# A change to a kernel

A Trainium2 kernel in raw Bass. Each change is traced through the code before it is run; then its result is given, and at the end why.

## The inputs

From the reference program:

~~~python
kernel_name = 'mk_seq_preln_d1_jaxref_r8_008e20'
~~~

The reference program's inputs, by name, type and shape:

~~~text
L0_attn_x: float32 [32, 256, 128]
L0_attn_W_in: float32 [512, 128]
L0_attn_conv_w: float32 [256, 1, 4]
L0_attn_conv_b: float32 [256]
L0_attn_W_gate: float32 [96, 256]
L0_attn_W_delta: float32 [256, 64]
L0_attn_delta_bias: float32 [256]
L0_attn_A_log: float32 [256, 16]
L0_attn_D: float32 [256]
L0_attn_W_out: float32 [128, 256]
L0_ffn_gate_w: float32 [8, 128]
L0_ffn_w_gate: float32 [8, 128, 176]
L0_ffn_w_up: float32 [8, 128, 176]
L0_ffn_w_down: float32 [8, 176, 128]
L0_ffn_sw_gate: float32 [128, 352]
L0_ffn_sw_up: float32 [128, 352]
L0_ffn_sw_down: float32 [352, 128]
~~~

## The kernel

This version passes the check below. Parts that the changes do not touch are left out, as marked.

~~~python
from contextlib import ExitStack
import concourse.bass as bass
from concourse import mybir
ALU = mybir.AluOpType
ACT = mybir.ActivationFunctionType
AX = mybir.AxisListType
F32 = mybir.dt.float32
F32R = mybir.dt.float32r
P = 128
SEQS, T, DIM = 32, 256, 128
HIDDEN, STATES, RANK, TAPS = 256, 16, 64, 4
HALVES = HIDDEN // P
TILES = T // P
GS = 4
CB = P // GS
JB = P // CB
SG = STATES // GS
GROUPS = HALVES * SG
GATES = RANK + 2 * STATES
EXPERTS, WIDTH, SHARED = 8, 176, 352
ROUTED = EXPERTS * WIDTH
FEATURES = ROUTED + SHARED
RCHUNKS = ROUTED // P
CHUNKS = -(-FEATURES // P)
# ... lines 25 to 27 left out
COMBS = -(-RCHUNKS // 2)
PARTS = 2
PRODUCTS = ((0, 0), (1, 0), (0, 1))
EPS = 1e-5
# ... lines 32 to 39 stand in the diff
    return list(range(2 * i, min(2 * i + 2, RCHUNKS)))
def build(nc, x, W_in, conv_w, conv_b, W_gate, W_delta, delta_bias, A_log, Dskip, W_out,
          gate_w, w_gate, w_up, w_down, sw_gate, sw_up, sw_down, out):
    with ExitStack() as ctx:
        def sb(name, shape, dt=F32):
            return ctx.enter_context(nc.sbuf_tensor(name, shape, dt))
        def sem(name):
            return ctx.enter_context(nc.semaphore(name))
# ... lines 48 to 61 left out
        gate_staged = state[:].rearrange("p b j t -> p (b j t)")[:, 0:FEATURES]
        up_staged = read[:].rearrange("p b j t -> p (b j t)")[:, 0:FEATURES]
        taps = sb("taps", [P, HALVES, TAPS])
        conv_bias = sb("conv_bias", [P, HALVES])
        delta_b = sb("delta_b", [P, HALVES])
# ... lines 67 to 74 left out
        wout = sb("wout", [P, HALVES, DIM])
        router = sb("router", [DIM, EXPERTS])
        ffn_gate = [sb(f"ffn_gate{i}", [DIM, FEATURES], F32R) for i in range(PARTS)]
# ... lines 78 to 83 stand in the diff
        x_in = [sb(f"x_in{i}", [P, TILES, DIM]) for i in range(RX)]
        stats1 = sb("stats1", [P, TILES, 6])
        stats2 = sb("stats2", [P, TILES, 6])
        mean_var = sb("mean_var", [P, 2 * TILES, 2])
# ... lines 88 to 91 left out
        xn = sb("xn", [P, TILES, DIM])
        xnT_parts = [sb(f"xnT_part{i}", [DIM, TAPS - 1 + T], F32R) for i in range(PARTS)]
        u = [sb(f"u{i}", [P, HALVES, T]) for i in range(2)]
# ... lines 95 to 100 stand in the diff
        inject = sb("inject", [P, RI, JB, T])
        y_gated = sb("y_gated", [P, HALVES, T])
        x1 = [sb(f"x1_{i}", [P, TILES, DIM]) for i in range(2)]
        xn2 = sb("xn2", [P, TILES, DIM])
        xn2T_parts = [[sb(f"xn2T{b}_part{i}", [DIM, T], F32R) for i in range(PARTS)] for b in range(2)]
        logit = sb("logit", [P, TILES, EXPERTS])
        ahead = sb("ahead", [P, TILES * EXPERTS, 2, EXPERTS])
        top = sb("top", [P, TILES])
        shifted = sb("shifted", [P, TILES, EXPERTS])
# ... lines 110 to 116 left out
        result = [sb(f"result{i}", [P, TILES, DIM]) for i in range(2)]
        decay_ps = ctx.enter_context(nc.psum_tensor("decay_ps", [P, 2, JB, T], F32))
        banks = [ctx.enter_context(nc.psum_tensor(f"work{i}_ps", [P, 512], F32)) for i in range(3)]
# ... lines 120 to 139 stand in the diff
        consts = sem("consts")
        ffn_loaded = sem("ffn_loaded")
        ffn_high = sem("ffn_high")
        ffn_ready = sem("ffn_ready")
        prep = sem("prep")
        prep_a = sem("prep_a")
        turned = sem("turned")
        weights_ready = sem("weights_ready")
        decay_zero = sem("decay_zero")
        x_loaded = [sem(f"x_loaded{i}") for i in range(RX)]
        stats_done = sem("stats_done")
        ln1_var = sem("ln1_var")
        ln2_var = sem("ln2_var")
        ln_small = sem("ln_small")
# ... lines 154 to 156 left out
        ln2_done = sem("ln2_done")
        xnT_mm = sem("xnT_mm")
        xnT_high = sem("xnT_high")
        xnT_low = sem("xnT_low")
# ... lines 161 to 163 left out
        gate_done = sem("gate_done")
        g_mm = sem("g_mm")
        g_done = sem("g_done")
# ... lines 167 to 169 left out
        z_mm = sem("z_mm")
# ... lines 171 to 180 stand in the diff
        decay_done = sem("decay_done")
# ... lines 182 to 185 left out
        y_taken = sem("y_taken")
        proj_mm = sem("proj_mm")
        x1_done = sem("x1_done")
        xn2T_mm = sem("xn2T_mm")
        xn2T_high = sem("xn2T_high")
        xn2T_low = sem("xn2T_low")
        logit_mm = sem("logit_mm")
        rank_steps = sem("rank_steps")
        tied_done = sem("tied_done")
        rank_done = sem("rank_done")
        shifted_done = sem("shifted_done")
# ... lines 197 to 203 left out
        h_done = sem("h_done")
        cb_mm = sem("cb_mm")
        hc_done = sem("hc_done")
        down_mm = sem("down_mm")
        result_done = sem("result_done")
# ... lines 209 to 235 left out
        def count(value):
            return max(value, 0)
        def steps(body):
            for k in range(-2, SEQS + 3):
                body(k, lambda lag, k=k: 0 <= k + lag < SEQS)
# ... lines 241 to 247 stand in the diff
        def _(sp):
# ... lines 249 to 341 left out
        def _(act):
# ... lines 343 to 355 left out
            def body(k, on):
                f = k - 2
                def silu(m):
                    r, at = rows(ORDER[m]), CHUNKS * f + m
                    act.wait_ge(gu_mm, at + 1)
                    act.wait_ge(h_done, count(at - 2))
                    act.activation(g_silu[m % 3][0:r, :], banks[BANK[m]][0:r, 0:T], ACT.Silu).then_inc(silu_done, 1)
                def decays(n, q):
                    half, g = divmod(q, SG)
                    at = GROUPS * n + q
                    act.wait_ge(rep_in[half], 16 * JB * (n + 1))
                    act.wait_ge(state_done, count(at - 1))
                    for j in range(JB):
                        col = (g * HALVES + half) * JB + j
                        last = act.activation(decay_ps[:, at % 2, j, 1:T], rep[n % 2][:, half * JB + j, 0, 1:T], ACT.Exp,
                                              scale=neg_a[:, col:col + 1])
                    last.then_inc(decay_done, 1)
                if on(1) or on(-2):
                    act.preload_act_table_set("silu_and_others")
                if on(1):
                    n = k + 1
                    act.wait_ge(conv_mm, n + 1)
                    act.wait_ge(sum_done, count(GROUPS * (n - 2) + SG + 1))
                    for half in range(HALVES):
                        last = act.activation(u[n % 2][:, half, :], conv_ps[:, half * T:(half + 1) * T], ACT.Silu,
                                              bias=conv_bias[:, half:half + 1])
# ... lines 382 to 387 stand in the diff
                    act.wait_ge(bc_out, 16 * n)
# ... lines 389 to 398 stand in the diff
                    act.copy(ffn_up[0][:], up_staged).then_inc(ffn_high, 1)
                if on(1) or on(0) or on(-2):
                    act.preload_act_table_set("exp_and_others")
                if on(-2):
                    act.wait_ge(shifted_done, f + 1)
                    act.activation(expd[:], shifted[:], ACT.Exp).then_inc(expd_done, 1)
                if on(0):
                    decays(k, 2)
# ... lines 407 to 433 stand in the diff
                    if on(-1):
# ... lines 435 to 457 stand in the diff
                    act.wait_ge(gate_mm, n + 1)
                    act.wait_ge(y_taken, count(HALVES * (n - 1)))
                    act.activation(gate[n % 2][:].rearrange("p c t -> p (c t)"), gate_ps[:],
# ... lines 461 to 471 stand in the diff
                    act.wait_ge(xnT_mm, n)
                    for j in range(TILES):
                        last = act.activation(xn[:, j, :], x_in[n % RX][:, j, :], ACT.Identity, scale=rstd[:, j:j + 1],
                                              bias=shift[:, j:j + 1])
                    last.then_inc(ln1_done, 1)
                if on(-1):
                    n = k - 1
                    act.wait_ge(ln_shift, k + 3)
                    act.wait_ge(xn2T_mm, n)
                    for j in range(TILES):
                        last = act.activation(xn2[:, j, :], x1[n % 2][:, j, :], ACT.Identity,
# ... lines 483 to 490 stand in the diff
                    act.wait_ge(gate_mm, n)
                    act.copy(xnT_parts[0][:, TAPS - 1:], xnT_ps).then_inc(xnT_high, 1)
                if on(-1):
                    n = k - 1
                    act.wait_ge(xn2T_mm, n + 1)
# ... lines 496 to 502 left out
        def _(dve):
            for part in xnT_parts:
                dve.memset(part[:, 0:TAPS - 1].bitcast(F32), 0.0).then_inc(prep, 1)
# ... lines 506 to 511 stand in the diff
                    dve.tensor_scalar(wconv_rows[:, half, tap, :], win_rows[:, half, :],
# ... lines 513 to 518 stand in the diff
                                turned_ps[:, half, :]).then_inc(weights_ready, 1)
            dve.wait_ge(prep_a, 1)
            dve.tensor_copy(router[:], banks[0][:, 0:EXPERTS]).then_inc(weights_ready, 1)
            dve.tensor_copy(conv_bias[:], turned_vectors[:, 0:HALVES]).then_inc(weights_ready, 1)
            dve.tensor_copy(delta_b[:], turned_vectors[:, HALVES:2 * HALVES]).then_inc(weights_ready, 1)
# ... lines 524 to 537 left out
            def body(k, on):
                f = k - 2
                def scan(q):
                    at = GROUPS * k + q
                    dve.wait_ge(decay_done, at + 1)
                    dve.wait_ge(inject_done, at + 1)
                    dve.wait_ge(read_done, count(at - RS + 1))
                    dve.tensor_tensor_scan(state[:, at % RS].rearrange("p j t -> p (j t)"),
                                           decay_ps[:, at % 2].rearrange("p j t -> p (j t)"),
                                           inject[:, at % RI].rearrange("p j t -> p (j t)"), 0.0,
                                           ALU.mult, ALU.add).then_inc(state_done, 1)
                def gated_up(m):
                    r, at = rows(ORDER[m]), CHUNKS * f + m
                    dve.wait_ge(silu_done, at + 1)
                    dve.wait_ge(down_mm, count(at - CHUNKS + 1))
                    dve.tensor_tensor(features[0:r, ORDER[m], :], g_silu[m % 3][0:r, :], banks[BANK[m]][0:r, T:2 * T],
                                      ALU.mult).then_inc(h_done, 1)
                def weigh(i):
                    chunks = comb_chunks(i)
                    to = features[:, chunks[0]:chunks[-1] + 1, :].rearrange("p c t -> p (c t)")
                    dve.wait_ge(cb_mm, COMBS * f + i + 1)
                    dve.wait_ge(h_done, CHUNKS * f + NSH + chunks[-1] + 1)
                    dve.tensor_tensor(to, to, banks[COMB_BANK[i]][:, 0:len(chunks) * T], ALU.mult).then_inc(hc_done, 1)
                def take_y(n, half):
                    dve.wait_ge(sum_done, GROUPS * n + SG * (half + 1))
# ... lines 563 to 650 stand in the diff
                                      ALU.add).then_inc(rank_done, 1)
                    dve.wait_ge(expd_done, f + 1)
                    dve.tensor_reduce(total[:], expd[:], AX.X, ALU.add).then_inc(comb_steps, 1)
                    dve.wait_ge(rank_done, f + 1)
                    dve.scalar_tensor_tensor(out=picked[:].rearrange("p j e -> p (j e)"), in0=rank_ps, scalar=1.5,
                                             in1=expd[:].rearrange("p j e -> p (j e)"), op0=ALU.is_lt,
# ... lines 657 to 665 stand in the diff
                    dve.scalar_tensor_tensor(out=comb_ps, in0=picked[:], scalar=SCALE,
                                             in1=inv_ps.unsqueeze(2).broadcast_to([P, TILES, EXPERTS]), op0=ALU.mult,
                                             op1=ALU.mult).then_inc(comb_steps, 1)
                    dve.wait_ge(comb_steps, 6 * f + 6)
                    dve.wait_ge(combT_mm, f)
                    dve.tensor_copy(comb_parts[:, :, 0:EXPERTS], comb_ps).then_inc(comb_split, 1)
                    dve.wait_ge(comb_split, 2 * f + 1)
# ... lines 673 to 724 stand in the diff
                    pe.transpose(turned_ps[:, half, tap * P:(tap + 1) * P], wconv_rows[:, half, tap, :], ident[:])
                pe.transpose(turned_ps[:, 2, cols], win_rows[:, HALVES + half, :], ident[:])
                pe.transpose(turned_ps[:, 2, (2 + half) * P:(3 + half) * P], wout_rows[:, cols], ident[:])
                pe.transpose(turned_ps[:, 3, half * P:half * P + GATES], wgate_rows[:, cols],
# ... lines 729 to 735 left out
            def body(k, on):
                f = k - 2
                def sum_states(n, q):
                    half, g = divmod(q, SG)
                    at = GROUPS * n + q
                    if g == 0:
                        pe.matmul(y_ps, skip[:, half, :], u[n % 2][:, half, :], start=True, stop=False,
                                  skip_group_check=True)
                    pe.wait_ge(read_done, at + 1)
                    for j in range(JB):
                        last = pe.matmul(y_ps[j * CB:(j + 1) * CB, :], sum_sel[:], read[:, at % RR, j, :],
                                         start=False, stop=(g == SG - 1), skip_group_check=True)
                    last.then_inc(sum_done, 1)
                def gate_up(m, n):
                    chunk, r, bank = ORDER[m], rows(ORDER[m]), banks[BANK[m]]
                    for side, weights in enumerate((ffn_gate, ffn_up)):
                        for w, d in PRODUCTS:
                            last = pe.matmul(bank[0:r, side * T:(side + 1) * T],
                                             weights[w][:, chunk * P:chunk * P + r], xn2T_parts[n % 2][d][:],
                                             start=(w + d == 0), stop=(d == 1))
                    last.then_inc(gu_mm, 1)
                def taken(m):
                    return CHUNKS * f + m + 1
                def spread_comb(i):
                    pe.wait_ge(combT_done, f + 1)
                    for at, chunk in enumerate(comb_chunks(i)):
                        last = pe.matmul(banks[COMB_BANK[i]][:, at * T:(at + 1) * T], csel[:, chunk * P:(chunk + 1) * P],
                                         combT[:], start=True, stop=True)
                    last.then_inc(cb_mm, 1)
                def down(m):
# ... lines 766 to 771 left out
                    for j in range(TILES):
                        last = pe.matmul(down_ps[:, j * DIM:(j + 1) * DIM], features[0:r, chunk, j * P:(j + 1) * P],
# ... lines 774 to 776 left out
                if on(1):
                    n = k + 1
                    pe.wait_ge(u_done, n + 1)
                    for half in range(HALVES):
# ... lines 781 to 824 stand in the diff
                    pe.wait_ge(comb_split, 2 * f + 2)
# ... lines 826 to 836 stand in the diff
                    if on(1):
                        pe.wait_ge(dd_done, k + 2)
# ... lines 839 to 855 stand in the diff
                                             xnT_parts[d][:, TAPS - 1:], start=(w + d == 0), stop=(d == 1))
                    last.then_inc(gate_mm, 1)
                if on(0):
# ... lines 859 to 867 stand in the diff
                        pe.wait_ge(result_done, f)
# ... lines 869 to 920 stand in the diff
                            if d == 1:
                                pe.wait_ge(xnT_low, n + 1)
                            for tap in range(TAPS):
                                last = pe.matmul(conv_ps[:, half * T:(half + 1) * T], wconv[w][:, half, tap, :],
# ... lines 925 to 948 stand in the diff
        'L0_ffn_w_up', 'L0_ffn_w_down', 'L0_ffn_sw_gate', 'L0_ffn_sw_up', 'L0_ffn_sw_down']
# ... lines 950 to 964 left out
~~~

## The check

Each version is built for the chip and then run in the instruction-level simulator with its race detector on. The run must end, and the outputs must be finite and agree with the reference within bounds. A version can fail by a data race, a semaphore race, a deadlock, NaN or inf, wrong values, a read of memory that it has not written, or a refusal by the build. The simulator fills memory that was never written with NaN and refuses most reads of bytes that still belong to an earlier tile.

## Change 1, to the kernel above

~~~diff
--- before.py
+++ after.py
@@ -32,8 +32,9 @@
 SCALE = 2.5
 LOW = 32
 RX, RI, RS, RR = 5, 4, 3, 3
-BANK = [2, 0, 2, 1, 0, 0, 1, 2, 0, 1, 2, 0, 1, 2]
-COMB_BANK = [0, 2, 0, 2, 0, 2]
+BANK = [0, 2, 1, 0, 2, 1, 0, 2, 0, 2, 1, 0, 2, 1]
+EARLY = 8
+COMB_BANK = [2, 0, 2, 0, 2, 0]
 def rows(chunk):
     return P if chunk < CHUNKS - 1 else LAST
 def comb_chunks(i):
@@ -78,6 +79,8 @@
         ffn_up = [sb(f"ffn_up{i}", [DIM, FEATURES], F32R) for i in range(PARTS)]
         ffn_down = sb("ffn_down", [P, CHUNKS, DIM])
         ident = sb("ident", [P, P])
+        neg_ident = sb("neg_ident", [P, P])
+        neg_one = sb("neg_one", [P, 1])
         sum_sel = sb("sum_sel", [P, CB])
         before = sb("before", [P, EXPERTS, EXPERTS])
         csel = sb("csel", [LOW + EXPERTS, ROUTED], F32R)
@@ -95,6 +98,8 @@
         gate = [sb(f"gate{i}", [P, HALVES, T]) for i in range(2)]
         g_sb = sb("g_sb", [GATES, T])
         z_e = sb("z_e", [P, HALVES, T])
+        z_w = sb("z_w", [P, HALVES, T])
+        z_kept = sb("z_kept", [P, HALVES, T])
         z_relu = sb("z_relu", [P, HALVES, T])
         dd = sb("dd", [P, HALVES, 2, T])
         bc = [sb(f"bc{i}", [P, 2, SG, T]) for i in range(2)]
@@ -120,20 +125,21 @@
         acc_ps = ctx.enter_context(nc.psum_tensor("acc_ps", [P, 512], F32))
         y_ps = acc_ps[:, 0:T]
         down_ps = acc_ps[:, T:2 * T]
-        conv_ps = banks[0]
-        g_ps = banks[0][0:GATES, 0:T]
-        xn2T_ps = banks[0][:, 0:T]
-        gate_ps = banks[1]
-        combT_ps = banks[1][0:LOW + EXPERTS, 0:T]
-        proj_ps = banks[2][:, 0:TILES * DIM]
-        z_ps = banks[2][:].rearrange("p (c t) -> p c t", c=HALVES)
-        xnT_ps = banks[2][:, 0:T]
-        logit_ps = banks[1][:, 0:16].rearrange("p (j e) -> p j e", j=TILES)
-        rank_ps = banks[1][:, 16:32]
-        picked_sum_ps = banks[1][:, 32:34]
-        inv_ps = banks[1][:, 34:36]
-        comb_ps = banks[1][:, 48:64].rearrange("p (j e) -> p j e", j=TILES)
-        equal_ps = banks[1][:, 128:256]
+        z_ps = banks[0][:].rearrange("p (c t) -> p c t", c=HALVES)
+        gate_ps = banks[0]
+        conv_ps = banks[1]
+        g_ps = banks[1][0:GATES, 0:T]
+        proj_ps = banks[1][:, 0:TILES * DIM]
+        delta_ps = banks[1][:].rearrange("p (c t) -> p c t", c=HALVES)
+        xnT_ps = banks[1][:, 0:T]
+        xn2T_ps = banks[1][:, 0:T]
+        combT_ps = banks[2][0:LOW + EXPERTS, 0:T]
+        logit_ps = banks[2][:, 0:16].rearrange("p (j e) -> p j e", j=TILES)
+        rank_ps = banks[2][:, 16:32]
+        picked_sum_ps = banks[2][:, 32:34]
+        inv_ps = banks[2][:, 34:36]
+        comb_ps = banks[2][:, 48:64].rearrange("p (j e) -> p j e", j=TILES)
+        equal_ps = banks[2][:, 128:256]
         bc_dram = nc.dram_tensor("bc_rows", (GS, 2, SG, T), F32).ap()
         w_loaded = sem("w_loaded")
         ident_steps = sem("ident_steps")
@@ -171,10 +177,10 @@
         z_abs_done = sem("z_abs_done")
         z_exp_done = sem("z_exp_done")
         z_one_done = sem("z_one_done")
-        z_lost_done = sem("z_lost_done")
+        z_relu_done = sem("z_relu_done")
+        z_kept_done = sem("z_kept_done")
         z_log_done = sem("z_log_done")
-        z_sum_done = sem("z_sum_done")
-        delta_done = sem("delta_done")
+        delta_mm = sem("delta_mm")
         du_done = sem("du_done")
         dd_done = sem("dd_done")
         rep_in = [sem(f"rep_in{i}") for i in range(HALVES)]
@@ -241,7 +247,7 @@
         turned_ps = decay_ps[:].rearrange("p w (g h) t -> p (w g) (h t)", h=2)
         turned_vectors = banks[0][:, 16:16 + 3 * HALVES]
         turned_a = banks[0][:, 32:32 + HALVES * JB * SG]
-        HIGH_STEPS = 4 * HALVES + 6 + HALVES
+        HIGH_STEPS = 4 * HALVES + 7 + HALVES
         WEIGHT_STEPS = HIGH_STEPS + 3 * HALVES
         block = ctx.enter_context(nc.Block())
         @block.sync
@@ -382,6 +388,7 @@
                     last.then_inc(u_done, 1)
                 if on(-2):
                     silu(0)
+                    silu(1)
                 if on(1):
                     n = k + 1
                     act.wait_ge(g_mm, n + 1)
@@ -389,10 +396,8 @@
                     act.wait_ge(z_mm, n)
                     act.copy(g_sb[:], g_ps).then_inc(g_done, 1)
                 if on(-2):
-                    silu(1)
-                    silu(2)
-                    silu(3)
-                    silu(4)
+                    for m in range(2, EARLY):
+                        silu(m)
                 if on(1) and not on(0):
                     act.wait_ge(ffn_loaded, 16 * len(ffn_loads))
                     act.copy(ffn_gate[0][:], gate_staged).then_inc(ffn_high, 1)
@@ -407,27 +412,33 @@
                 if on(1):
                     n = k + 1
                     act.wait_ge(z_mm, n + 1)
-                    act.wait_ge(delta_done, n)
+                    act.wait_ge(delta_mm, n)
                     for half in range(HALVES):
                         last = act.activation(z_e[:, half, :], z_ps[:, half, :], ACT.Abs, bias=delta_b[:, half:half + 1])
                     last.then_inc(z_abs_done, 1)
                     for half in range(HALVES):
-                        act.activation(z_relu[:, half, :], z_ps[:, half, :], ACT.Relu, bias=delta_b[:, half:half + 1])
+                        last = act.activation(z_relu[:, half, :], z_ps[:, half, :], ACT.Relu,
+                                              bias=delta_b[:, half:half + 1])
+                    last.then_inc(z_relu_done, 1)
                     act.wait_ge(z_abs_done, n + 1)
                     act.activation(z_e[:], z_e[:], ACT.Exp, scale=-1.0).then_inc(z_exp_done, 1)
                     act.wait_ge(z_exp_done, n + 1)
-                    act.activation(z_ps, z_e[:], ACT.Identity, bias=1.0).then_inc(z_one_done, 1)
-                if on(0):
-                    decays(k, 3)
+                    act.activation(z_w[:], z_e[:], ACT.Identity, bias=1.0).then_inc(z_one_done, 1)
+                    act.wait_ge(z_one_done, n + 1)
+                    act.activation(z_kept[:], z_w[:], ACT.Identity, bias=neg_one[:, 0:1]).then_inc(z_kept_done, 1)
                 if on(-2):
                     act.wait_ge(combT_mm, f + 1)
                     act.wait_ge(cb_mm, COMBS * f)
                     act.copy(combT[:], combT_ps).then_inc(combT_done, 1)
                 if on(0):
+                    decays(k, 3)
                     decays(k, 4)
-                    decays(k, 5)
+                if on(2) or on(-1) or on(1):
+                    act.preload_act_table_set("natural_log")
+                if on(1):
+                    n = k + 1
+                    act.activation(z_w[:], z_w[:], ACT.Ln).then_inc(z_log_done, 1)
                 if on(2) or on(-1):
-                    act.preload_act_table_set("natural_log")
                     act.wait_ge(ln_shift, k + 2)
                     if on(2):
                         act.wait_ge(ln1_var, TILES * (k + 3))
@@ -435,23 +446,19 @@
                         act.wait_ge(ln2_var, TILES * k)
                     act.activation(log_var[:], mean_var[:, :, 1], ACT.Ln, bias=eps[:, 0:1]).then_inc(ln_small, 1)
                     act.activation(neg_mean[:], mean_var[:, :, 0], ACT.Copy, scale=-1.0).then_inc(ln_small, 1)
-                if on(1):
-                    n = k + 1
-                    act.wait_ge(z_lost_done, n + 1)
-                    act.activation(z_ps, z_ps, ACT.Ln).then_inc(z_log_done, 1)
                 if on(1) or on(-2):
                     act.preload_act_table_set("silu_and_others")
                 if on(-2):
-                    silu(5)
-                    silu(6)
+                    silu(EARLY)
+                    silu(EARLY + 1)
                 if on(1):
                     n = k + 1
                     act.wait_ge(du_done, n + 1)
                     for half in range(HALVES):
                         act.wait_ge(rep_in[half], 16 * JB * n)
-                    act.copy(dd[:, :, 0, :], z_ps).then_inc(dd_done, 1)
-                if on(-2):
-                    for m in range(7, CHUNKS):
+                    act.copy(dd[:, :, 0, :], delta_ps).then_inc(dd_done, 1)
+                if on(-2):
+                    for m in range(EARLY + 2, CHUNKS):
                         silu(m)
                 if on(1):
                     n = k + 1
@@ -461,11 +468,14 @@
                                    ACT.Silu).then_inc(gate_done, 1)
                 if on(2) or on(-1):
                     act.preload_act_table_set("exp_and_others")
+                if on(0):
+                    decays(k, 5)
+                    decays(k, 6)
                 if on(2) or on(-1):
                     act.wait_ge(ln_small, 2 * (k + 3))
                     act.activation(rstd[:], log_var[:], ACT.Exp, scale=-0.5).then_inc(ln_rstd, 1)
                 if on(0):
-                    decays(k, 6)
+                    decays(k, 7)
                 if on(2):
                     n = k + 2
                     act.wait_ge(ln_shift, k + 3)
@@ -483,8 +493,6 @@
                                               scale=rstd[:, TILES + j:TILES + j + 1],
                                               bias=shift[:, TILES + j:TILES + j + 1])
                     last.then_inc(ln2_done, 1)
-                if on(0):
-                    decays(k, 7)
                 if on(2):
                     n = k + 2
                     act.wait_ge(xnT_mm, n + 1)
@@ -506,6 +514,7 @@
             dve.memset(comb_parts[:].bitcast(F32), 0.0).then_inc(prep, 1)
             dve.memset(mean_var[:], 1.0).then_inc(prep, 1)
             dve.memset(eps[:], EPS).then_inc(prep, 1)
+            dve.memset(neg_one[:], -1.0).then_inc(prep, 1)
             dve.wait_ge(w_loaded, 16 * len(setup_loads))
             for half in range(HALVES):
                 for tap in range(TAPS):
@@ -513,6 +522,7 @@
                                       taps[:, half, tap:tap + 1], None, ALU.mult).then_inc(prep, 1)
             dve.wait_ge(consts, 5)
             dve.tensor_copy(csel[:], csel_rows).then_inc(weights_ready, 1)
+            dve.tensor_scalar(neg_ident[:], ident[:], -1.0, None, ALU.mult).then_inc(weights_ready, 1)
             dve.wait_ge(turned, 1)
             for half in range(HALVES):
                 dve.tensor_copy(wconv[0][:, half, :, :].rearrange("d k h -> d (k h)"),
@@ -563,88 +573,44 @@
                     dve.wait_ge(proj_mm, n)
                     dve.wait_ge(gate_done, n + 1)
                     dve.tensor_tensor(y_gated[:, half, :], y_ps, gate[n % 2][:, half, :], ALU.mult).then_inc(y_taken, 1)
+                def chunks(*ms):
+                    if on(-2):
+                        for m in ms:
+                            gated_up(m)
                 if on(0):
                     scan(0)
-                if on(-2):
-                    dve.wait_ge(logit_mm, f + 1)
-                    dve.tensor_copy(logit[:], logit_ps).then_inc(rank_steps, 1)
-                    dve.tensor_reduce(top[:], logit_ps, AX.X, ALU.max).then_inc(rank_steps, 1)
-                    gated_up(0)
-                    dve.wait_ge(rank_steps, 4 * f + 2)
-                    dve.tensor_tensor(shifted[:], logit_ps, top[:].unsqueeze(2).broadcast_to([P, TILES, EXPERTS]),
-                                      ALU.subtract).then_inc(shifted_done, 1)
-                    theirs = logit[:].unsqueeze(2).broadcast_to([P, TILES, EXPERTS, EXPERTS])
-                    mine = logit_ps.unsqueeze(3).broadcast_to([P, TILES, EXPERTS, EXPERTS])
-                    dve.tensor_tensor(equal_ps.rearrange("p (j e o) -> p j e o", j=TILES, e=EXPERTS), theirs, mine,
-                                      ALU.is_equal).then_inc(rank_steps, 1)
-                    dve.tensor_tensor(ahead[:, :, 0, :].rearrange("p (j e) o -> p j e o", j=TILES), theirs, mine,
-                                      ALU.is_gt).then_inc(rank_steps, 1)
+                chunks(0, 1)
                 if on(-1):
                     take_y(k - 1, 1)
-                if on(-2):
-                    dve.wait_ge(rank_steps, 4 * f + 4)
-                    dve.tensor_tensor(ahead[:, :, 1, :].rearrange("p (j e) o -> p j e o", j=TILES),
-                                      equal_ps.rearrange("p (j e o) -> p j e o", j=TILES, e=EXPERTS),
-                                      before[:].unsqueeze(1).broadcast_to([P, TILES, EXPERTS, EXPERTS]),
-                                      ALU.mult).then_inc(tied_done, 1)
+                chunks(2)
                 if on(-3):
                     n = k - 3
                     dve.wait_ge(down_mm, CHUNKS * (n + 1))
                     dve.wait_ge(stored[n % 2], 16 * (n // 2))
                     dve.tensor_tensor(result[n % 2][:].rearrange("p j d -> p (j d)"), down_ps,
                                       x1[n % 2][:].rearrange("p j d -> p (j d)"), ALU.add).then_inc(result_done, 1)
+                chunks(3, 4)
+                if on(0):
+                    scan(1)
+                chunks(5)
                 if on(2):
                     n = k + 2
                     dve.wait_ge(x_loaded[n % RX], 16 * (n // RX + 1))
                     for j in range(TILES):
                         last = dve.bn_stats(stats1[:, j, :], x_in[n % RX][:, j, :])
                     last.then_inc(stats_done, 1)
-                if on(-2):
-                    gated_up(1)
+                chunks(6, 7)
                 if on(2):
                     n = k + 2
                     dve.wait_ge(stats_done, n + 1 + count(k - 1))
                     dve.wait_ge(ln_small, 2 * (k + 2))
                     for j in range(TILES):
                         dve.bn_aggr(mean_var[:, j, :], stats1[:, j, :]).then_inc(ln1_var, 1)
-                if on(-2):
-                    gated_up(2)
-                if on(0):
-                    scan(1)
-                if on(-2):
-                    gated_up(3)
                 if on(-1):
                     n = k - 1
                     dve.wait_ge(proj_mm, n + 1)
                     dve.tensor_tensor(x1[n % 2][:].rearrange("p j d -> p (j d)"), proj_ps,
                                       x_in[n % RX][:].rearrange("p j d -> p (j d)"), ALU.add).then_inc(x1_done, 1)
-                if on(-2):
-                    gated_up(4)
-                if on(-1):
-                    n = k - 1
-                    dve.wait_ge(x1_done, n + 1)
-                    for j in range(TILES):
-                        last = dve.bn_stats(stats2[:, j, :], x1[n % 2][:, j, :])
-                    last.then_inc(stats_done, 1)
-                    dve.wait_ge(stats_done, min(k + 3, SEQS) + n + 1)
-                    dve.wait_ge(ln_small, 2 * (k + 2))
-                    for j in range(TILES):
-                        dve.bn_aggr(mean_var[:, TILES + j, :], stats2[:, j, :]).then_inc(ln2_var, 1)
-                if on(1) and not on(0):
-                    dve.wait_ge(ffn_high, PARTS)
-                    dve.tensor_tensor(ffn_gate[1][:], gate_staged, ffn_gate[0][:].bitcast(F32),
-                                      ALU.subtract).then_inc(ffn_ready, 1)
-                    dve.tensor_tensor(ffn_up[1][:], up_staged, ffn_up[0][:].bitcast(F32),
-                                      ALU.subtract).then_inc(ffn_ready, 1)
-                if on(0):
-                    scan(2)
-                if on(1):
-                    n = k + 1
-                    dve.wait_ge(z_one_done, n + 1)
-                    dve.scalar_tensor_tensor(out=z_e[:], in0=z_ps, scalar=1.0, in1=z_e[:], op0=ALU.subtract,
-                                             op1=ALU.subtract).then_inc(z_lost_done, 1)
-                if on(0):
-                    scan(3)
                 if on(-2):
                     dve.wait_ge(tied_done, f + 1)
                     dve.tensor_reduce(rank_ps, ahead[:].rearrange("p r w o -> p r (w o)"), AX.X,
@@ -657,9 +623,29 @@
                                              op1=ALU.mult).then_inc(comb_steps, 1)
                     dve.wait_ge(comb_steps, 6 * f + 2)
                     dve.tensor_reduce(picked_sum_ps, picked[:], AX.X, ALU.add).then_inc(comb_steps, 1)
+                if on(-1):
+                    n = k - 1
+                    dve.wait_ge(x1_done, n + 1)
+                    for j in range(TILES):
+                        last = dve.bn_stats(stats2[:, j, :], x1[n % 2][:, j, :])
+                    last.then_inc(stats_done, 1)
+                if on(-2):
                     dve.wait_ge(comb_steps, 6 * f + 3)
                     dve.scalar_tensor_tensor(out=denom[:], in0=total[:], scalar=1e-20, in1=picked_sum_ps, op0=ALU.mult,
                                              op1=ALU.add).then_inc(comb_steps, 1)
+                if on(-1):
+                    n = k - 1
+                    dve.wait_ge(stats_done, min(k + 3, SEQS) + n + 1)
+                    dve.wait_ge(ln_small, 2 * (k + 2))
+                    for j in range(TILES):
+                        dve.bn_aggr(mean_var[:, TILES + j, :], stats2[:, j, :]).then_inc(ln2_var, 1)
+                if on(1) and not on(0):
+                    dve.wait_ge(ffn_high, PARTS)
+                    dve.tensor_tensor(ffn_gate[1][:], gate_staged, ffn_gate[0][:].bitcast(F32),
+                                      ALU.subtract).then_inc(ffn_ready, 1)
+                    dve.tensor_tensor(ffn_up[1][:], up_staged, ffn_up[0][:].bitcast(F32),
+                                      ALU.subtract).then_inc(ffn_ready, 1)
+                if on(-2):
                     dve.wait_ge(comb_steps, 6 * f + 4)
                     dve.reciprocal(inv_ps, denom[:]).then_inc(comb_steps, 1)
                     dve.wait_ge(comb_steps, 6 * f + 5)
@@ -673,52 +659,67 @@
                     dve.tensor_tensor(comb_parts[:, :, LOW:], comb_ps, comb_parts[:, :, 0:EXPERTS].bitcast(F32),
                                       ALU.subtract).then_inc(comb_split, 1)
                 if on(0):
-                    scan(4)
-                if on(1):
-                    n = k + 1
-                    dve.wait_ge(z_log_done, n + 1)
-                    dve.wait_ge(z_lost_done, n + 1)
-                    dve.tensor_tensor(z_ps, z_ps, z_e[:], ALU.subtract).then_inc(z_sum_done, 1)
-                    dve.wait_ge(z_sum_done, n + 1)
-                    dve.tensor_tensor(z_ps, z_ps, z_relu[:], ALU.add).then_inc(delta_done, 1)
-                    dve.wait_ge(delta_done, n + 1)
+                    scan(2)
+                    scan(3)
+                if on(1):
+                    n = k + 1
+                    dve.wait_ge(delta_mm, n + 1)
                     for half in range(HALVES):
                         dve.wait_ge(rep_in[half], 16 * JB * n)
-                    dve.tensor_tensor(dd[:, :, 1, :], z_ps, u[n % 2][:], ALU.mult).then_inc(du_done, 1)
-                if on(0):
+                    dve.tensor_tensor(dd[:, :, 1, :], delta_ps, u[n % 2][:], ALU.mult).then_inc(du_done, 1)
+                chunks(8, 9, 10)
+                if on(0):
+                    scan(4)
                     take_y(k, 0)
-                if on(-2):
-                    gated_up(5)
-                    gated_up(6)
-                    gated_up(7)
+                chunks(11, 12, 13)
                 if on(0):
                     scan(5)
                 if on(-2):
-                    for m in range(8, CHUNKS):
-                        gated_up(m)
+                    for i in range(4):
+                        weigh(i)
                 if on(0):
                     scan(6)
-                if on(-2):
-                    for i in range(COMBS):
-                        weigh(i)
-                if on(0):
-                    scan(7)
                 if on(2):
                     n = k + 2
                     dve.wait_ge(xnT_high, n + 1)
                     dve.tensor_tensor(xnT_parts[1][:, TAPS - 1:], xnT_ps, xnT_parts[0][:, TAPS - 1:].bitcast(F32),
                                       ALU.subtract).then_inc(xnT_low, 1)
+                if on(-2):
+                    weigh(4)
                 if on(-1):
                     n = k - 1
                     dve.wait_ge(xn2T_high, n + 1)
                     dve.tensor_tensor(xn2T_parts[n % 2][1][:], xn2T_ps, xn2T_parts[n % 2][0][:].bitcast(F32),
                                       ALU.subtract).then_inc(xn2T_low, 1)
+                if on(-2):
+                    weigh(5)
+                if on(0):
+                    scan(7)
+                if on(-1):
+                    n = k - 1
+                    dve.wait_ge(logit_mm, n + 1)
+                    dve.tensor_copy(logit[:], logit_ps).then_inc(rank_steps, 1)
+                    dve.tensor_reduce(top[:], logit_ps, AX.X, ALU.max).then_inc(rank_steps, 1)
+                    dve.wait_ge(rank_steps, 4 * n + 2)
+                    dve.tensor_tensor(shifted[:], logit_ps, top[:].unsqueeze(2).broadcast_to([P, TILES, EXPERTS]),
+                                      ALU.subtract).then_inc(shifted_done, 1)
+                    theirs = logit[:].unsqueeze(2).broadcast_to([P, TILES, EXPERTS, EXPERTS])
+                    mine = logit_ps.unsqueeze(3).broadcast_to([P, TILES, EXPERTS, EXPERTS])
+                    dve.tensor_tensor(equal_ps.rearrange("p (j e o) -> p j e o", j=TILES, e=EXPERTS), theirs, mine,
+                                      ALU.is_equal).then_inc(rank_steps, 1)
+                    dve.tensor_tensor(ahead[:, :, 0, :].rearrange("p (j e) o -> p j e o", j=TILES), theirs, mine,
+                                      ALU.is_gt).then_inc(rank_steps, 1)
+                    dve.wait_ge(rank_steps, 4 * n + 4)
+                    dve.tensor_tensor(ahead[:, :, 1, :].rearrange("p (j e) o -> p j e o", j=TILES),
+                                      equal_ps.rearrange("p (j e o) -> p j e o", j=TILES, e=EXPERTS),
+                                      before[:].unsqueeze(1).broadcast_to([P, TILES, EXPERTS, EXPERTS]),
+                                      ALU.mult).then_inc(tied_done, 1)
             steps(body)
         @block.tensor
         def _(pe):
             pe.wait_ge(w_loaded, 16 * len(setup_loads))
             pe.wait_ge(consts, 5)
-            pe.wait_ge(prep, PARTS + 3 + HALVES * TAPS)
+            pe.wait_ge(prep, PARTS + 4 + HALVES * TAPS)
             for half in range(HALVES):
                 cols = slice(half * P, (half + 1) * P)
                 for tap in range(TAPS):
@@ -781,44 +782,45 @@
                         last = pe.matmul(g_ps, wg[:, half, :], u[n % 2][:, half, :], start=(half == 0),
                                          stop=(half == HALVES - 1))
                     last.then_inc(g_mm, 1)
+                if on(-1):
+                    sum_states(k - 1, GROUPS - 1)
                 if on(-2):
                     if on(1):
                         pe.wait_ge(g_done, k + 2)
-                    gate_up(1, f)
-                if on(-1):
-                    sum_states(k - 1, GROUPS - 1)
-                if on(-2):
-                    pe.wait_ge(h_done, taken(0))
                     gate_up(2, f)
-                    pe.wait_ge(tied_done, f + 1)
-                    gate_up(3, f)
-                    pe.wait_ge(h_done, taken(1))
-                    gate_up(4, f)
+                    for m, freed in ((3, 0), (4, 1), (5, 2)):
+                        pe.wait_ge(h_done, taken(freed))
+                        gate_up(m, f)
+                if on(0):
+                    pe.wait_ge(y_taken, HALVES * k)
+                    pe.wait_ge(result_done, count(k - 2))
+                    sum_states(k, 0)
+                if on(-2):
+                    for m, freed in ((6, 3), (7, 4)):
+                        pe.wait_ge(h_done, taken(freed))
+                        gate_up(m, f)
                 if on(-1):
                     n = k - 1
                     if on(-2):
-                        pe.wait_ge(h_done, taken(2))
+                        pe.wait_ge(h_done, taken(5))
+                    elif on(1):
+                        pe.wait_ge(g_done, k + 2)
                     pe.wait_ge(y_taken, HALVES * (n + 1))
                     for j in range(TILES):
                         for half in range(HALVES):
                             last = pe.matmul(proj_ps[:, j * DIM:(j + 1) * DIM], y_gated[:, half, j * P:(j + 1) * P],
                                              wout[:, half, :], start=(half == 0), stop=(half == HALVES - 1))
                     last.then_inc(proj_mm, 1)
-                if on(0):
-                    pe.wait_ge(y_taken, HALVES * k)
-                    pe.wait_ge(result_done, count(k - 2))
-                    sum_states(k, 0)
                 if on(1):
                     n = k + 1
                     pe.wait_ge(g_done, n + 1)
-                    if on(-1):
-                        pe.wait_ge(x1_done, k)
+                    if on(-2):
+                        pe.wait_ge(h_done, taken(6))
+                    else:
+                        pe.wait_ge(gate_done, n)
                     for half in range(HALVES):
                         last = pe.matmul(z_ps[:, half, :], wdelta[:, half, :], g_sb[0:RANK, :], start=True, stop=True)
                     last.then_inc(z_mm, 1)
-                if on(-2):
-                    pe.wait_ge(h_done, taken(4))
-                    gate_up(5, f)
                 if on(0):
                     sum_states(k, 1)
                 if on(-2):
@@ -826,11 +828,32 @@
                     for j in range(TILES):
                         last = pe.transpose(combT_ps[:, j * P:(j + 1) * P], comb_parts[:, j, :].bitcast(F32), ident[:])
                     last.then_inc(combT_mm, 1)
+                    if on(1):
+                        pe.wait_ge(z_relu_done, k + 2)
+                    else:
+                        pe.wait_ge(h_done, taken(6))
+                    gate_up(8, f)
+                if on(1):
+                    n = k + 1
+                    if on(-1):
+                        pe.wait_ge(x1_done, k)
+                    delta_all = delta_ps.rearrange("p c t -> p (c t)")
+                    pe.wait_ge(z_exp_done, n + 1)
+                    pe.matmul(delta_all, ident[:], z_e[:].rearrange("p c t -> p (c t)"), start=True, stop=False)
+                    pe.wait_ge(z_kept_done, n + 1)
+                    pe.matmul(delta_all, neg_ident[:], z_kept[:].rearrange("p c t -> p (c t)"), start=False, stop=False)
+                    pe.wait_ge(z_relu_done, n + 1)
+                    pe.matmul(delta_all, ident[:], z_relu[:].rearrange("p c t -> p (c t)"), start=False, stop=False)
                 if on(0):
                     sum_states(k, 2)
                 if on(-2):
                     pe.wait_ge(combT_done, f + 1)
-                    gate_up(6, f)
+                    gate_up(9, f)
+                if on(1):
+                    n = k + 1
+                    pe.wait_ge(z_log_done, n + 1)
+                    pe.matmul(delta_all, ident[:], z_w[:].rearrange("p c t -> p (c t)"), start=False,
+                              stop=True).then_inc(delta_mm, 1)
                 if on(0):
                     sum_states(k, 3)
                 if on(-2):
@@ -839,17 +862,17 @@
                     elif on(-1):
                         pe.wait_ge(x1_done, k)
                     else:
-                        pe.wait_ge(h_done, taken(2))
-                    gate_up(7, f)
-                    for m, freed in ((8, 5), (9, 6), (10, 7), (11, 8), (12, 9), (13, 10)):
+                        pe.wait_ge(h_done, taken(5))
+                    gate_up(10, f)
+                    for m, freed in ((11, 8), (12, 9), (13, 10)):
                         pe.wait_ge(h_done, taken(freed))
                         gate_up(m, f)
                 if on(1):
                     n = k + 1
                     if on(-2):
-                        pe.wait_ge(h_done, taken(12))
+                        pe.wait_ge(h_done, taken(11))
                     else:
-                        pe.wait_ge(gate_done, n)
+                        pe.wait_ge(z_relu_done, n + 1)
                     for half in range(HALVES):
                         for w, d in PRODUCTS:
                             last = pe.matmul(gate_ps[:, half * T:(half + 1) * T], wo[w][:, half, :],
@@ -859,9 +882,12 @@
                     pe.wait_ge(y_taken, HALVES * k + 1)
                     sum_states(k, 4)
                 if on(-2):
-                    pe.wait_ge(h_done, taken(11))
+                    pe.wait_ge(h_done, taken(12))
                     spread_comb(0)
-                    pe.wait_ge(h_done, taken(13))
+                    if on(1):
+                        pe.wait_ge(gate_done, k + 2)
+                    else:
+                        pe.wait_ge(h_done, taken(11))
                     spread_comb(1)
                     if not on(0):
                         pe.wait_ge(y_taken, HALVES * SEQS)
@@ -869,52 +895,57 @@
                     down(0)
                     down(1)
                     down(2)
+                    for i in (2, 3):
+                        pe.wait_ge(hc_done, COMBS * f + i - 1)
+                        spread_comb(i)
+                        down(2 * i - 1)
+                        down(2 * i)
                 if on(0):
                     sum_states(k, 5)
-                if on(-2):
-                    pe.wait_ge(hc_done, COMBS * f + 1)
-                    spread_comb(2)
-                    pe.wait_ge(hc_done, COMBS * f + 2)
-                    spread_comb(3)
-                    for m in range(3, 7):
-                        down(m)
-                    pe.wait_ge(hc_done, COMBS * f + 3)
-                    spread_comb(4)
-                    pe.wait_ge(hc_done, COMBS * f + 4)
-                    spread_comb(5)
-                    down(7)
-                    down(8)
                 if on(2):
                     n = k + 2
                     if on(-2):
-                        pe.wait_ge(hc_done, COMBS * (f + 1))
+                        pe.wait_ge(h_done, taken(13))
                     elif on(1):
                         pe.wait_ge(dd_done, k + 2)
                     pe.wait_ge(ln1_done, n + 1)
                     for j in range(TILES):
                         last = pe.transpose(xnT_ps[:, j * P:(j + 1) * P], xn[:, j, :], ident[:])
                     last.then_inc(xnT_mm, 1)
-                if on(-1):
-                    n = k - 1
+                if on(-2):
+                    pe.wait_ge(hc_done, COMBS * f + 3)
+                    spread_comb(4)
+                    down(7)
+                    down(8)
+                if on(-1):
+                    n = k - 1
+                    if on(2):
+                        pe.wait_ge(xnT_low, k + 3)
+                    elif on(-2):
+                        pe.wait_ge(h_done, taken(13))
+                    pe.wait_ge(ln2_done, n + 1)
+                    for j in range(TILES):
+                        last = pe.transpose(xn2T_ps[:, j * P:(j + 1) * P], xn2[:, j, :], ident[:])
+                    last.then_inc(xn2T_mm, 1)
+                if on(-2):
+                    pe.wait_ge(hc_done, COMBS * f + 4)
+                    spread_comb(5)
+                    down(9)
+                    down(10)
+                if on(0):
+                    sum_states(k, 6)
+                if on(-1):
+                    n = k - 1
+                    pe.wait_ge(xn2T_low, n + 1)
                     if on(-2):
                         pe.wait_ge(hc_done, COMBS * f + 5)
-                    elif on(1):
-                        pe.wait_ge(g_done, k + 2)
-                    pe.wait_ge(ln2_done, n + 1)
-                    for j in range(TILES):
-                        last = pe.transpose(xn2T_ps[:, j * P:(j + 1) * P], xn2[:, j, :], ident[:])
-                    last.then_inc(xn2T_mm, 1)
-                if on(0):
-                    sum_states(k, 6)
-                if on(-2):
-                    for m in range(9, CHUNKS):
-                        down(m)
+                    for j in range(TILES):
+                        for d in range(PARTS):
+                            last = pe.matmul(logit_ps[:, j, :], xn2T_parts[n % 2][d][:, j * P:(j + 1) * P].bitcast(F32),
+                                             router[:], start=(d == 0), stop=(d == PARTS - 1))
+                    last.then_inc(logit_mm, 1)
                 if on(2):
                     n = k + 2
-                    if on(-1):
-                        pe.wait_ge(xn2T_low, k)
-                    elif on(1):
-                        pe.wait_ge(g_done, k + 2)
                     pe.wait_ge(xnT_high, n + 1)
                     for half in range(HALVES):
                         for w, d in PRODUCTS:
@@ -925,24 +956,21 @@
                                                  xnT_parts[d][:, tap:tap + T], start=(w + d + tap == 0),
                                                  stop=(d == 1 and tap == TAPS - 1))
                     last.then_inc(conv_mm, 1)
-                if on(-1):
-                    n = k - 1
-                    pe.wait_ge(xn2T_low, n + 1)
-                    if on(1):
-                        pe.wait_ge(gate_done, k + 2)
-                    elif on(-2):
-                        pe.wait_ge(h_done, taken(12))
-                    for j in range(TILES):
-                        for d in range(PARTS):
-                            last = pe.matmul(logit_ps[:, j, :], xn2T_parts[n % 2][d][:, j * P:(j + 1) * P].bitcast(F32),
-                                             router[:], start=(d == 0), stop=(d == PARTS - 1))
-                    last.then_inc(logit_mm, 1)
+                if on(-2):
+                    for m in (11, 12, 13):
+                        down(m)
+                if on(-1):
+                    n = k - 1
                     if k == 1:
                         pe.wait_ge(ffn_ready, PARTS)
                         pe.wait_ge(ffn_loaded, 16 * len(ffn_loads))
-                    if not on(2) and on(-2):
+                    if on(-2):
                         pe.wait_ge(hc_done, COMBS * (f + 1))
+                    else:
+                        pe.wait_ge(gate_done, k + 2)
                     gate_up(0, n)
+                    pe.wait_ge(tied_done, n + 1)
+                    gate_up(1, n)
             steps(body)
 _INS = ['L0_attn_x', 'L0_attn_W_in', 'L0_attn_conv_w', 'L0_attn_conv_b', 'L0_attn_W_gate', 'L0_attn_W_delta',
         'L0_attn_delta_bias', 'L0_attn_A_log', 'L0_attn_D', 'L0_attn_W_out', 'L0_ffn_gate_w', 'L0_ffn_w_gate',
~~~

### Trace

1. Diff in order.
- BANK and COMB_BANK are remapped; EARLY = 8.
- New SBUF: neg_ident (512 B), neg_one, z_w and z_kept (2048 B each).
- PSUM views move. Bank 0 holds z, gate. Bank 1 holds conv, g, proj, delta, xnT, xn2T. Bank 2 holds combT and the router views.
- Semaphores: z_lost, z_sum and delta_done become z_relu_done, z_kept_done and delta_mm. HIGH_STEPS rises by 1.
- ACT: silu grouping, z_w/z_kept, Ln and decays move.
- DVE: one memset and one tensor_scalar are added, `z_ps` arithmetic is removed, ranking moves to the end of iteration k-1, scans and chunks are reordered.
- PE: prep count +1, delta sums by matmul, and new waits in front of most bank users.

2. Setup counts. `prep` had memsets 2+1+1+1 = 5 plus 8 multiplies, which equals PARTS+3+8. It now has 6+8, matching `PARTS + 4 + HALVES * TAPS`. `weights_ready` gains one increment before the high copies, matching `+ 7`. neg_one is read by ACT only after `z_mm`, which comes from a PE that waited on the full prep. neg_ident is written under `consts` >= 5, which is also what PE uses for ident. PE's own weights_ready wait is in left-out lines. Those counts agree.

3. Delta arithmetic. The old form was ln(w) - ((w-1) - e) + relu. The new one sums ident·z_e, -ident·z_kept, ident·z_relu and ident·z_w after Ln, with start only on the first. The output is [128, 512] fp32, one bank, SBUF operands: legal. Between start and stop PE runs sum_states (acc bank) and gate_up(9) (BANK[9] = 2), so no other `start` touches bank 1. z_e, z_w, z_kept and z_relu are rewritten only after `act.wait_ge(delta_mm, n)`. Ln overwrites z_w, in place, after z_kept's read in ScalarE's program order. Same value as before.

4. Bank 0 in a middle trip, k = 10, f = 8. gate_up(3) waits taken(0), gate_up(6) waits taken(3), z waits taken(6), gate_up(8) waits z_relu_done 12, gate_up(11) waits taken(8), gate_ps waits taken(11), spread_comb(1) waits gate_done 12, spread 3 waits hc 2, spread 5 waits hc 4, gate_up(0) waits hc 6. Each is the previous tenant's last reader.

5. Bank 2, same trip. gate_up(4) waits taken(1), gate_up(7) waits taken(4); DVE writes rank_ps only after gated_up(7). combT waits comb_split 2f+2, gate_up(9) waits combT_done, gate_up(12) waits taken(9), spread 0 waits taken(12), spread 2 waits hc 1, spread 4 waits hc 3, logits wait hc 5, gate_up(1) waits tied_done. Every hand-over is covered.

6. Bank 1, same trip. gate_up(2) waits g_done 12, gate_up(5) waits taken(2), proj waits taken(5), delta waits x1_done 10, gate_up(10) waits dd_done 12, gate_up(13) waits taken(10), xnT waits taken(13), xn2T waits xnT_low 13, and conv follows the logits, which waited `xn2T_low`. So in the middle trip conv's first write comes after xnT_ps has been read by both ACT and DVE.

7. Does that hold where xn2T is absent? on(-1) is false for k = -2, -1, 0. At k = -2, n = 0, PE issues the xnT transpose into bank 1, skips xn2T and logits, and reaches `pe.wait_ge(xnT_high, n + 1)`, value 1. The removed lines there waited xn2T_low or g_done, neither of them xnT_low. The products run (0,0), (1,0), (0,1), and the only other wait is `if d == 1: pe.wait_ge(xnT_low, n + 1)`. Hence eight matmuls with d = 0 write `conv_ps[:, 0:T]`, i.e. banks[1][:, 0:256], after xnT_high = 1 only.

8. The reader on the other side: DVE does `dve.wait_ge(xnT_high, n + 1)` and then `dve.tensor_tensor(xnT_parts[1]..., xnT_ps, ..., ALU.subtract).then_inc(xnT_low, 1)`. xnT_ps is banks[1][:, 0:T], the same bytes. Both engines are released by the same increment and nothing orders DVE's read before PE's write. Before the change xnT_ps was in bank 2 and conv_ps in bank 0, so the early d = 0 matmuls were harmless. The skill's PSUM page also makes TensorE write against VectorE read in one bank × quadrant a collision. Could an earlier wait hide it? For k = -2 DVE has only stats and bn_aggr before, and PE only the transpose; neither orders the pair.

9. Trips k = -1 and k = 0 repeat it: xnT waits dd_done, then conv waits only xnT_high. From k = 1, xn2T's `pe.wait_ge(xnT_low, k + 3)` closes it.

10. Deadlock check. PE reaches conv without needing DVE, and DVE's xnT_low needs only ACT's copy. In the middle trip decays(4) needs scan(2), after combT's DVE work; ACT copies combT before decays(3); PE issues delta_mm after z_log, and DVE waits for it after scan(3). decays(7) needs scan(5), which precedes weigh(0). weigh(4) needs spread_comb(4), after the xnT transpose, which needs ln1_done from ACT after decays(7). No cycle appears. SBUF growth is about 4.6 KiB; the total cannot be formed from printed lines.

11. Weighing: the space sum is open, but nothing printed shows a refusal. The bank 1 overlap is present in the first body trip on every schedule as an unordered pair, and would be met before any output comparison. The forecast is a data race between PE's first conv matmuls and DVE's read of xnT_ps.

Verdict before the run: it fails with a data race (chance of passing: 4 in 100).

### Result

The version failed with a data race.

~~~text
PsumBankConflict: PSUM bank conflict (core 0): PE WRITE(work1_ps) and the earlier DVE READ(work1_ps) both use PSUM bank 5, partitions 0-31, and nothing orders them: the earlier instruction is DVE instruction #35 and engine PE is only synchronized with DVE instructions through #34.
Prior Instruction I-7785 : DVE TensorTensor wait:S[xnT_high]>=1 out=[dt.float32r@xnT_part1_set+3:[[259, 128], [1, 256]]] in=[dt.float32@work1_ps_set:[[512, 128], [1, 256]], dt.float32@xnT_part0_set+3:[[259, 128], [1, 256]]] op=AluOpType.subtract  update:S[xnT_low]++1
Current Instruction I-12769 :  PE Matmult wait:S[xnT_high]>=1 out=[dt.float32@work1_ps_set:[[512, 128], [1, 256]]] in=[dt.float32r@xnT_part0_set:[[259, 128], [1, 256]], dt.float32r@wconv0_set:[[1024, 128], [1, 128]]] start_tensor_calc=True stop_tensor_calc=False tile_size=(128, 128) tile_position=(0, 0) 
~~~

## Trying a fix

Steps 7 to 9 found it. The PE Matmult waits only for xnT_high >= 1 and writes work1_ps, while DVE TensorTensor #35, released by the same increment, still reads xnT_ps there. Its xnT_low increment must precede conv's first product at k = -2, -1 and 0, where the xn2T wait is absent.

~~~diff
--- before.py
+++ after.py
@@ -948,4 +948,5 @@
                     n = k + 2
                     pe.wait_ge(xnT_high, n + 1)
+                    pe.wait_ge(xnT_low, n + 1)
                     for half in range(HALVES):
                         for w, d in PRODUCTS:
~~~

The added wait puts every conv product after DVE's subtract, which itself follows ACT's copy. In trips with xn2T the count was already reached. No cycle shows: before xnT_low, DVE needs only PE work issued ahead of conv. No count or space changes. The remaining risk is a second fault hidden behind this early one, in the left-out lines, the edge trips or the new delta values; the printed bank hand-overs recount cleanly. Chance of passing: 82 in 100.

The patched version passed the check.

The pass confirms that conv's first write, ordered after DVE's read, satisfies the check, which shows no further fault; the patched version was not run on a chip. It cures the fault. The price is the overlap of conv's half 0, d = 0 products with DVE's subtract at k = -2, -1 and 0. From k = 1 the count is already reached. The wait under `if d == 1:` is now redundant, and giving conv_ps another bank would be a larger change.

## Why change 1 failed

The rule: a shared increment orders neither of the two engines it releases against the other, so a bank's next writer has to be ordered after each other engine's last read of the bank in the same quadrant, by that read's own increment or by one that can only come after it. Each engine runs its own instruction stream. Before the change separate banks kept the pair apart.

A chip would be exposed too: by the skill's PSUM page two such accesses that meet raise PSUM_COLLISION, and the read mostly gets wrong data, and the matmul could also overwrite unread values. Not run on a chip.

The trace in hindsight. The forecast was right, and steps 7 and 8 decided it. Step 7's count of eight d = 0 matmuls before the wait, two products times four taps, recounts correctly. Step 6's protection in the middle trip and step 9's from k = 1 stand in the code.

Step 3's "Same value as before" holds for the formula only: the order of the additions changed, so the rounding can differ. Side remarks of step 10 are off, and none touches the forecast. The new SBUF tensors take 512 + 4 + 2 x 2048 = 4612 bytes per partition, about 4.5 KiB and not 4.6. PE does need DVE to reach conv, since ACT waits on DVE's ln1_var before the normalisation that raises ln1_done; what PE did not need in the first trips is DVE's subtract. That subtract also stands behind DVE's earlier queue, such as scan(6) at k = 0, so ACT's copy is not all that xnT_low needs.

The patched version alters only the conv waits, so its pass settles for the check step 10's finding of no deadlock, the space sum it left open, and PE's own weights_ready wait, which step 2 left to lines not printed. Step 9's repeats at k = -1 and 0 were not seen failing, since the check stopped at the first pair; the added wait covers them as well.

To carry over. When PSUM views are remapped so that a matmul's output shares a bank with another view, such as its own input's staging view, check that the first matmul, in edge trips too, is ordered after every engine's last read of that view, not only the first reader's.
